# DLRM tower: embedding lookups, pairwise dot products and a three-layer MLP

A Trainium2 kernel in raw Bass, and a series of changes to it. Each change is traced through the code, then its result is given.

The kernel takes the batch in chunks of two 128-sample tiles and software-pipelines them: each pass over the list `ROUND` runs steps of the previous, the current and the next chunk, after a fill pass that starts the first. Six tables are looked up as one-hot matmuls and the other twenty fields are gathered by the Pool engine; the tensor engine turns both into `vecs`, forms Gram products, transposes the pairs and runs three dense layers. The vector engine builds one-hots, transposes Gram blocks into `inter` and computes the low halves of split operands, while the scalar engine evacuates most of PSUM and computes the high halves. The tensor, vector and scalar engines walk the same step list, and explicit semaphores such as `tr_ready`, `tr_evac`, `gram_ready`, `gram_evac`, `samples_up` and `tower_evac` carry every dependency between engines. The sync queue loads ids, dense inputs, the six looked-up tables and the weights of the first two layers, the tables and weights through the two `staged` buffers.

## The inputs

The reference program's inputs, by name, type and shape:

~~~text
r_dense_x: float32 [2048, 128]
ids: int32 [2048, 26]
tbl_0: float32 [1250, 128]
tbl_1: float32 [125000, 128]
tbl_2: float32 [1000, 128]
tbl_3: float32 [1000, 128]
tbl_4: float32 [1250, 128]
tbl_5: float32 [12500, 128]
tbl_6: float32 [12500, 128]
tbl_7: float32 [1000, 128]
tbl_8: float32 [12500, 128]
tbl_9: float32 [1000, 128]
tbl_10: float32 [1000, 128]
tbl_11: float32 [1000, 128]
tbl_12: float32 [1250, 128]
tbl_13: float32 [1250, 128]
tbl_14: float32 [12500, 128]
tbl_15: float32 [1250, 128]
tbl_16: float32 [12500, 128]
tbl_17: float32 [1250, 128]
tbl_18: float32 [1000, 128]
tbl_19: float32 [1250, 128]
tbl_20: float32 [1250, 128]
tbl_21: float32 [1000, 128]
tbl_22: float32 [1000, 128]
tbl_23: float32 [12500, 128]
tbl_24: float32 [1250, 128]
tbl_25: float32 [1000, 128]
W_top1: float32 [479, 512]
b_top1: float32 [512]
W_top2: float32 [512, 256]
b_top2: float32 [256]
W_top3: float32 [256, 1]
~~~

## The kernel

This version passes the check below.

~~~python
from contextlib import ExitStack
from itertools import product
import numpy as np
import concourse.bass as bass
from concourse import mybir
F32 = mybir.dt.float32
F32R = mybir.dt.float32r
I32 = mybir.dt.int32
ALU = mybir.AluOpType
ACT = mybir.ActivationFunctionType
P = 128
FIELDS = 26
VECS = FIELDS + 1
SLOT = 32
PER_MM = P // SLOT
QS = P // PER_MM
TILES_PER_CHUNK = 2
FGROUP = 4
LOOKED_UP = [2, 3, 7, 9, 10, 18]
GROUPS = [[0, 4, 8, 12], [1, 6, 11, 16], [5, 13, 21], [14, 20, 26], [15, 17, 19], [22, 23, 24, 25]]
GATHERED = [f for group in GROUPS for f in group if f < FIELDS]
assert sorted(GATHERED + LOOKED_UP) == list(range(FIELDS))
BANK = 512
PAIRS = FIELDS * VECS // 2
FIRST_PAIR = [f * (f - 1) // 2 for f in range(VECS)]
GRAM_M = P - SLOT + FIELDS
GRAM_Q = 8
def dlrm_tower(nc, x, ids, lookup_ids, tables, w1, b1, w2, b2, w3, y):
    B, D = x.shape
    T = B // P
    CHUNKS = T // TILES_PER_CHUNK
    H1, H2 = w1.shape[1], w2.shape[1]
    M1, M2 = H1 // P, H2 // P
    NCOL = TILES_PER_CHUNK * P
    SQ = TILES_PER_CHUNK * QS
    PAIR_CHUNKS = [(c, min(P, PAIRS - c)) for c in range(0, PAIRS, P)]
    K1 = len(PAIR_CHUNKS) + 1
    ROWS = tables[LOOKED_UP[0]].shape[0]
    KT = -(-ROWS // P)
    KP = ROWS // KT
    assert all(tables[f].shape[0] == ROWS == KT * KP for f in LOOKED_UP)
    NL = len(LOOKED_UP)
    ONEHOTS = NL // 2
    assert NL == 2 * ONEHOTS
    x_v = x.rearrange("(p t) d -> p t d", t=T)
    ids_v = ids.rearrange("(p t) f -> p t f", t=T)
    y_v = y.rearrange("(p t) o -> p (t o)", t=T)
    with ExitStack() as ctx:
        def sb(name, shape, dt=F32):
            return ctx.enter_context(nc.sbuf_tensor(name, shape, dt))
        def ps(name, shape):
            return ctx.enter_context(nc.psum_tensor(name, shape, F32))
        def sem(name):
            return ctx.enter_context(nc.semaphore(name))
        idx = [sb(f"idx{s}", [P, FIELDS], I32) for s in range(2)]
        rows = [sb(f"rows{s}", [P, len(GATHERED) + 1, D]) for s in range(2)]
        place = {f: n for n, f in enumerate(GATHERED + [FIELDS])}
        vecs = sb("vecs", [P, TILES_PER_CHUNK, QS, PER_MM, SLOT])
        staged = [sb(f"staged{b}", [P, KT * D]) for b in range(2)]
        table_hi = sb("table_hi", [KP, NL, KT, D], F32R)
        table_lo = sb("table_lo", [KP, NL, KT, D], F32R)
        row_no_i = sb("row_no_i", [KP, KT], I32)
        row_no = sb("row_no", [KP, KT])
        ids_bc = [sb(f"ids_bc{h}", [KP, ONEHOTS, NCOL], I32) for h in range(2)]
        onehot = sb("onehot", [KP, ONEHOTS, KT, NCOL], F32R)
        gram = sb("gram", [P, FIELDS, TILES_PER_CHUNK, QS])
        inter = sb("inter", [P, TILES_PER_CHUNK, FIRST_PAIR[-1] + SLOT])
        pairs_hi = sb("pairs_hi", [P, len(PAIR_CHUNKS), NCOL], F32R)
        pairs_lo = sb("pairs_lo", [P, len(PAIR_CHUNKS), NCOL], F32R)
        dense_next = sb("dense_next", [P, NCOL])
        dense_hi = sb("dense_hi", [P, NCOL], F32R)
        dense_lo = sb("dense_lo", [P, NCOL], F32R)
        hid1 = [sb(f"hid1_{b}", [P, NCOL]) for b in range(2)]
        hid1_hi = sb("hid1_hi", [P, M1, NCOL], F32R)
        hid1_lo = sb("hid1_lo", [P, M1, NCOL], F32R)
        hid2 = sb("hid2", [P, M2, NCOL])
        w1_hi = sb("w1_hi", [P, K1, H1], F32R)
        w1_lo = sb("w1_lo", [P, K1, H1], F32R)
        w2_hi = sb("w2_hi", [P, M1, H2], F32R)
        w2_lo = sb("w2_lo", [P, M1, H2], F32R)
        w3_sb = sb("w3_sb", [P, M2])
        b1_sb = sb("b1_sb", [P, M1])
        b2_sb = sb("b2_sb", [P, M2])
        y_sb = sb("y_sb", [P, T])
        ident = sb("ident", [P, P])
        tr_ps = [ps(f"tr_ps{b}", [P, FGROUP, P]) for b in range(2)]
        gram_ps = [ps(f"gram_ps{b}", [P, 2, BANK]) for b in range(2)]
        tower_ps = [ps(f"tower_ps{b}", [P, BANK]) for b in range(2)]
        weights_loaded = sem("weights_loaded")
        staged_loaded = [sem(f"staged_loaded{b}") for b in range(2)]
        staged_hi = sem("staged_hi")
        staged_split = sem("staged_split")
        hi_ready = sem("hi_ready")
        hid1_split = sem("hid1_split")
        row_no_done = sem("row_no_done")
        row_no_ready = sem("row_no_ready")
        ids_bc_loaded = [sem(f"ids_bc_loaded{h}") for h in range(2)]
        onehot_ready = [sem(f"onehot_ready{n}") for n in range(ONEHOTS)]
        idx_loaded = [sem(f"idx_loaded{s}") for s in range(2)]
        rows_loaded = [[sem(f"rows_loaded{s}_{g}") for g in range(len(GROUPS))] for s in range(2)]
        dense_loaded = [sem(f"dense_loaded{s}") for s in range(2)]
        ident_zeroed = sem("ident_zeroed")
        ident_ready = sem("ident_ready")
        pads_ready = sem("pads_ready")
        samples_up = [sem(f"samples_up{s}") for s in range(TILES_PER_CHUNK)]
        dense_ready = sem("dense_ready")
        tr_ready = sem("tr_ready")
        tr_evac = sem("tr_evac")
        gram_ready = sem("gram_ready")
        gram_evac = [sem(f"gram_evac{b}") for b in range(2)]
        tower_ready = sem("tower_ready")
        tower_evac = [sem(f"tower_evac{b}") for b in range(2)]
        y_stored = sem("y_stored")
        pool_gate = sem("pool_gate")
        pe_gate = sem("pe_gate")
        NG = len(GROUPS)
        TRS = NL + TILES_PER_CHUNK * NG
        GR = QS // GRAM_Q
        GRS = TILES_PER_CHUNK * GR
        SPLITS = 1 + len(PAIR_CHUNKS)
        def between(a, b):
            out, used = [], 0
            for n, step in enumerate(a):
                out.append(step)
                until = len(b) * (n + 1) // len(a)
                out += b[used:until]
                used = until
            return out + b[used:]
        N_P = len(PAIR_CHUNKS)
        S0, S1, S2, H0, H1 = 18, 4, 10, 20, 24
        def of(chunk, stage, *counts):
            return [(chunk, stage, *at) for at in product(*counts)]
        rows_of = lambda s: of(0, "rows", [s], range(NG))
        grams_of = lambda s: of(0, "gram", [s], range(GR))
        samples_of = lambda s: of(0, "samples", [s], range(1, VECS))
        onehots_of = lambda h: of(1, "onehots", [h], range(ONEHOTS), range(KT))
        before = lambda steps: [(chunk - 1, *step) for chunk, *step in steps]
        lookups = of(1, "lookup", range(NL))
        pairs, layer1s = of(-1, "pairs", range(N_P)), of(-1, "layer1", range(M1))
        layer2s, layer3s = of(-1, "layer2", range(M2)), of(-1, "layer3", range(TILES_PER_CHUNK))
        ROUND = (between(between(before(lookups[ONEHOTS:]), rows_of(0)[:3]) + between(rows_of(0)[3:], pairs[:2]),
                         between(before(onehots_of(1)[H1:]), before(samples_of(1)[S2:])))
                 + between(between(grams_of(0), pairs[2:] + layer1s[:3]), onehots_of(0)[:H0])
                 + between(layer1s[3:] + between(rows_of(1)[:-1], layer2s), onehots_of(0)[H0:] + samples_of(0)[:S0])
                 + rows_of(1)[-1:] + layer3s
                 + between(grams_of(1), samples_of(0)[S0:])
                 + of(0, "dense") + samples_of(1)[:S1]
                 + between(lookups[:ONEHOTS], between(onehots_of(1)[:H1], samples_of(1)[S1:S2])))
        FILL = []
        for n in range(ONEHOTS):
            FILL += of(1, "onehots", [0], [n], range(KT)) + of(1, "split", [n])
        for n in range(ONEHOTS):
            FILL += of(1, "lookup", [n]) + of(1, "onehots", [1], [n], range(KT)) + of(1, "split", [ONEHOTS + n])
        TR_USE = {tuple(at): n for n, at in enumerate(
            [at for ahead in (1, 0) for chunk, *at in ROUND if chunk == ahead and at[0] in ("lookup", "rows")])}
        assert len(TR_USE) == TRS and all(TR_USE["lookup", n] < TR_USE["rows", 0, NG - 1] for n in range(NL))
        AT_P = 0
        AT_1 = AT_P + N_P
        AT_2 = AT_1 + M1
        AT_3 = AT_2 + M2
        USES = AT_3 + 1
        assert USES % 2 == 0 and TRS % 2 == 0 and GRS % 2 == 0
        def chunks_of_w1(c, n):
            return [(w1_hi[0:n, c, :], w1_lo[0:n, c, :], w1[c * P:c * P + n, :])]
        pair_rows = [chunks_of_w1(c, size)[0] for c, (at, size) in enumerate(PAIR_CHUNKS)]
        dense_rows = (w1_hi[:, K1 - 1, :], w1_lo[:, K1 - 1, :], w1[PAIRS:PAIRS + D, :])
        LOADS = [[(table_hi[:, n].rearrange("p k d -> p (k d)"), table_lo[:, n].rearrange("p k d -> p (k d)"),
                   tables[f].rearrange("(p k) d -> p (k d)", k=KT))] for n, f in enumerate(LOOKED_UP)]
        w1_parts = pair_rows + [dense_rows]
        LOADS += [w1_parts[c:c + 2] for c in range(0, K1, 2)]
        LOADS += [[(w2_hi[:, c, :], w2_lo[:, c, :], w2[c * P:(c + 1) * P, :]) for c in range(M1)]]
        def staged_at(load):
            at = 0
            for hi, lo, src in LOADS[load]:
                rows_, cols = src.shape
                yield staged[load % 2][0:rows_, at:at + cols], hi, lo, src
                at += cols
        def staged_count(load):
            return 16 * sum(len(LOADS[n]) for n in range(load % 2, load + 1, 2))
        def gathered(g, chunks):
            return 16 * len([f for f in GROUPS[g] if f < FIELDS]) * chunks
        def transposed(s, chunks):
            return TRS * (chunks - 1) + TR_USE["rows", s, NG - 1] + 1
        def lookup_out(n):
            return tr_ps[TR_USE["lookup", n] % 2][:, 0:TILES_PER_CHUNK, :]
        block = ctx.enter_context(nc.Block())
        @block.sync
        def _(sp):
            def load_ids_bc(h, chunk):
                sp.dma_start(ids_bc[h][:], lookup_ids[h * ONEHOTS:(h + 1) * ONEHOTS, bass.ds(chunk * NCOL, NCOL)]
                             .unsqueeze(0).to_broadcast([KP, ONEHOTS, NCOL])).then_inc(ids_bc_loaded[h], 16)
            def load_next_ids_bc(h, chunk):
                sp.wait_ge(onehot_ready[ONEHOTS - 1], 2 * chunk - 1 + h)
                load_ids_bc(h, chunk)
            def load_idx(s, i):
                t = bass.ds(i * TILES_PER_CHUNK + s, 1)
                sp.dma_start(idx[s][:], ids_v[:, t, :].rearrange("p a f -> p (a f)")).then_inc(idx_loaded[s], 16)
            def load_dense(s, i):
                t = bass.ds(i * TILES_PER_CHUNK + s, 1)
                sp.dma_start(rows[s][:, place[FIELDS], :],
                             x_v[:, t, :].rearrange("p a d -> p (a d)")).then_inc(dense_loaded[s], 16)
            def load_tiles(i):
                for s in range(TILES_PER_CHUNK):
                    sp.wait_ge(tr_ready, transposed(s, i))
                    load_idx(s, i)
                    load_dense(s, i)
            load_idx(0, 0)
            load_ids_bc(0, 0)
            for n in range(len(LOADS)):
                if n >= 2:
                    sp.wait_ge(staged_split, n - 1)
                for dst, _, _, src in staged_at(n):
                    sp.dma_start(dst, src).then_inc(staged_loaded[n % 2], 16)
                if n == 1:
                    for s in range(TILES_PER_CHUNK):
                        if s > 0:
                            load_idx(s, 0)
                        load_dense(s, 0)
                    load_ids_bc(1, 0)
                if n == NL:
                    load_next_ids_bc(0, 1)
            with sp.Fori(1, CHUNKS - 1) as i:
                load_next_ids_bc(1, i)
                load_tiles(i)
                load_next_ids_bc(0, i + 1)
            load_next_ids_bc(1, CHUNKS - 1)
            load_tiles(CHUNKS - 1)
            for b in range(2):
                sp.wait_ge(tower_evac[b], CHUNKS * USES // 2 + 1)
            sp.dma_start(y_v, y_sb[:]).then_inc(y_stored, 16)
            sp.wait_ge(y_stored, 16)
        @block.gpsimd
        def _(pool):
            pool.memset(ident[:], 0.0).then_inc(ident_zeroed, 1)
            pool.wait_ge(ident_zeroed, 1)
            pool.affine_select(out=ident[:], in_=ident[:], compare_op=ALU.not_equal, fill=1.0, base=0,
                               pattern=[[-1, P]], channel_multiplier=1).then_inc(ident_ready, 1)
            pool.iota(row_no_i[:], pattern=[[1, KT]], base=0, channel_multiplier=KT).then_inc(row_no_done, 1)
            def gather_tile(i, s, first=False):
                if not first:
                    pool.wait_ge(tr_ready, transposed(s, i))
                pool.wait_ge(idx_loaded[s], 16 * i + 16)
                pool.sem_inc(pool_gate)
                for g, group in enumerate(GROUPS):
                    for f in group:
                        if f < FIELDS:
                            pool.indirect_dma_start(
                                out=rows[s][:, place[f], :], out_offset=None, in_=tables[f][:, :],
                                in_offset=bass.IndirectOffsetOnAxis(ap=idx[s][:, f:f + 1], axis=0),
                            ).then_inc(rows_loaded[s][g], 16)
            for s in range(TILES_PER_CHUNK):
                gather_tile(0, s, first=True)
            with pool.Fori(1, CHUNKS) as i:
                for s in range(TILES_PER_CHUNK):
                    gather_tile(i, s)
        @block.tensor
        def _(pe):
            pe.wait_ge(ident_ready, 1)
            def look_up(i, n, first=False):
                pe.wait_ge(tr_evac, TRS * i + TR_USE["lookup", n] + 1)
                pe.wait_ge(onehot_ready[n % ONEHOTS], 2 * i + n // ONEHOTS + 1)
                if first:
                    pe.wait_ge(staged_split, n + 1)
                products = [(part, k) for part in (table_hi, table_lo) for k in range(KT)]
                for part, k in products:
                    last = nc.tensor.matmul(lookup_out(n), part[:, n, k, :], onehot[:, n % ONEHOTS, k, :],
                                            start=(part, k) == products[0], stop=(part, k) == products[-1])
                last.then_inc(tr_ready, 1)
            def transpose_rows(i, s, g):
                group = GROUPS[g]
                n = TR_USE["rows", s, g]
                pe.wait_ge(rows_loaded[s][g], gathered(g, i + 1))
                if FIELDS in group:
                    pe.wait_ge(dense_loaded[s], 16 * (i + 1))
                pe.wait_ge(tr_evac, TRS * i + n + 1)
                for k, f in enumerate(group):
                    last = nc.tensor.transpose(tr_ps[n % 2][:, k, :], rows[s][:, place[f], :], ident[:])
                last.then_inc(tr_ready, 1)
            def gram_products(i, s, r):
                if r == 0:
                    pe.wait_ge(tr_evac, transposed(s, i + 1) + 2)
                n = s * GR + r
                pe.wait_ge(gram_evac[n % 2], 2 * (GRS // 2 * i + n // 2 + 1))
                for k in range(GRAM_Q):
                    q = r * GRAM_Q + k
                    o = gram_ps[n % 2][0:GRAM_M, k // 4, (k % 4) * PER_MM * FIELDS:(k % 4 + 1) * PER_MM * FIELDS]
                    last = nc.tensor.matmul(o, vecs[:, s, q, :, :].rearrange("p j f -> p (j f)")[:, 0:GRAM_M],
                                            vecs[:, s, q, :, 1:VECS], start=True, stop=True)
                last.then_inc(gram_ready, 1)
            def tower_bank(i, n):
                pe.wait_ge(tower_evac[n % 2], USES // 2 * i + n // 2 + 1)
                return tower_ps[n % 2]
            def tower_evacuated(i, n):
                for b in range(2):
                    pe.wait_ge(tower_evac[b], USES // 2 * i + (n + 1 - b) // 2 + 1)
            def pairs_up(i, c):
                at, size = PAIR_CHUNKS[c]
                done = next((f - 1 for f in range(1, VECS) if FIRST_PAIR[f] >= at + size), FIELDS)
                for up in samples_up:
                    pe.wait_ge(up, FIELDS * i + done + 1)
                o = tower_bank(i, AT_P + c)
                for s in range(TILES_PER_CHUNK):
                    last = nc.tensor.transpose(o[0:size, s * P:(s + 1) * P], inter[:, s, at:at + size], ident[:])
                last.then_inc(tower_ready, 1)
            def products(out, terms):
                for n, (w, x) in enumerate(terms):
                    last = nc.tensor.matmul(out, w, x, start=n == 0, stop=n == len(terms) - 1)
                last.then_inc(tower_ready, 1)
            def layer1(i, m):
                if m == 0:
                    pe.wait_ge(dense_ready, i + 1)
                    tower_evacuated(i, AT_1)
                o = tower_bank(i, AT_1 + m)
                terms = []
                for c, (at, size) in enumerate(PAIR_CHUNKS + [(PAIRS, D)]):
                    w_hi, w_lo = (w[0:size, c, m * P:(m + 1) * P] for w in (w1_hi, w1_lo))
                    x_hi, x_lo = ((pairs_hi[0:size, c, :], pairs_lo[0:size, c, :]) if at < PAIRS
                                  else (dense_hi[:], dense_lo[:]))
                    terms += [(w_hi, x_hi), (w_hi, x_lo), (w_lo, x_hi)]
                products(o[:, 0:NCOL], terms)
            def layer2(i, m):
                if m == 0:
                    pe.wait_ge(hid1_split, M1 * (i + 1) + 2)
                o = tower_bank(i, AT_2 + m)
                terms = []
                for c in range(M1):
                    w_hi, w_lo = (w[:, c, m * P:(m + 1) * P] for w in (w2_hi, w2_lo))
                    terms += [(w_hi, hid1_hi[:, c, :]), (w_hi, hid1_lo[:, c, :]), (w_lo, hid1_hi[:, c, :])]
                products(o[:, 0:NCOL], terms)
            def layer3(i, s):
                if s == 0:
                    tower_evacuated(i, AT_3)
                o = tower_bank(i, AT_3)
                for c in range(M2):
                    last = nc.tensor.matmul(o[:, s:s + 1], hid2[:, c, s * P:(s + 1) * P], w3_sb[:, c:c + 1],
                                            start=c == 0, stop=c == M2 - 1)
                if s == TILES_PER_CHUNK - 1:
                    last.then_inc(tower_ready, 1)
            stages = {"rows": transpose_rows, "gram": gram_products, "pairs": pairs_up,
                      "layer1": layer1, "layer2": layer2, "layer3": layer3}
            def take_round(i, chunks, first=False, steps=ROUND):
                for chunk, stage, *at in steps:
                    if chunk in chunks:
                        if stage == "lookup":
                            look_up(i + chunk, *at, first)
                        elif stage in stages:
                            stages[stage](i + chunk, *at)
            take_round(-1, [1], first=True, steps=FILL)
            take_round(0, [0, 1], first=True)
            pe.wait_ge(staged_split, len(LOADS))
            pe.wait_ge(weights_loaded, 16 * 3)
            with pe.Fori(1, CHUNKS - 1) as i:
                take_round(i, [-1, 0, 1])
            take_round(CHUNKS - 1, [-1, 0])
            take_round(CHUNKS, [-1])
        def evacuate(eng, copy, quads, relu=None, make_onehots=None, subtract=None):
            act_too = subtract is None
            def split_load(load):
                parts = list(staged_at(load))
                if act_too:
                    eng.wait_ge(staged_loaded[load % 2], staged_count(load))
                    for whole, hi, lo, _ in parts:
                        last = copy(hi, whole)
                    last.then_inc(staged_hi, 1)
                else:
                    eng.wait_ge(staged_hi, load + 1)
                    for whole, hi, lo, _ in parts:
                        last = subtract(lo, whole, hi)
                    last.then_inc(staged_split, 1)
            def evac_lookup(i, n):
                if act_too:
                    eng.wait_ge(tr_ready, TRS * i + TR_USE["lookup", n] + 1)
                    out = vecs[:, :, :, :, LOOKED_UP[n]].rearrange("p s q j -> p s j q")
                    src = lookup_out(n).rearrange("p s (j q) -> p s j q", j=PER_MM)
                    copy(out, src).then_inc(tr_evac, 1)
            def evac_rows(i, s, g):
                if not act_too:
                    return
                group = GROUPS[g]
                n = TR_USE["rows", s, g]
                step = group[1] - group[0]
                eng.wait_ge(tr_ready, TRS * i + n + 1)
                out = vecs[:, s, :, :, group[0]:group[-1] + 1:step].rearrange("p q j f -> p f j q")
                src = tr_ps[n % 2][:, 0:len(group), :].rearrange("p f (j q) -> p f j q", j=PER_MM)
                if group[-1] == FIELDS:
                    copy(dense_next[:, s * P:(s + 1) * P], tr_ps[n % 2][:, len(group) - 1, :])
                copy(out, src).then_inc(tr_evac, 1)
            def evac_gram(i, s, r, first):
                n = s * GR + r
                eng.wait_ge(gram_ready, GRS * i + n + 1)
                if r == 0 and not first:
                    eng.wait_ge(samples_up[s], FIELDS * i + 1)
                for j in quads:
                    quad = slice(j * SLOT, min((j + 1) * SLOT, GRAM_M))
                    src = gram_ps[n % 2][quad, :, 0:4 * PER_MM * FIELDS].rearrange(
                        "p b (k j f) -> p b k j f", k=4, j=PER_MM)[:, :, :, j, :]
                    out = gram[quad, :, s, r * GRAM_Q:(r + 1) * GRAM_Q].rearrange(
                        "p f (b k) -> p b k f", b=2)
                    last = copy(out, src)
                last.then_inc(gram_evac[n % 2], 1)
            def samples(i, s, f):
                if f == 1:
                    for b in range(2):
                        eng.wait_ge(gram_evac[b], 2 * (GRS // 2 * i + (s + 1) * GR // 2 + 1))
                eng.wait_ge(samples_up[s], FIELDS * i + f)
                nc.vector.transpose(inter[:, s, FIRST_PAIR[f]:FIRST_PAIR[f] + SLOT],
                                    gram[:, f - 1, s, :]).then_inc(samples_up[s], 1)
            def keep_dense(i):
                if act_too:
                    eng.wait_ge(tr_evac, TRS * (i + 1) + 2)
                    copy(dense_hi[:], dense_next[:]).then_inc(hi_ready, 1)
                else:
                    eng.wait_ge(hi_ready, SPLITS * i + 1)
                    subtract(dense_lo[:], dense_next[:], dense_hi[:]).then_inc(dense_ready, 1)
            def evac_tower(i, stage, at):
                n = {"pairs": AT_P, "layer1": AT_1, "layer2": AT_2, "layer3": AT_3}[stage] + at
                o = tower_ps[n % 2]
                if stage == "pairs":
                    size = PAIR_CHUNKS[at][1]
                    src = o[0:size, 0:NCOL]
                    hi, lo = (part[0:size, at, :] for part in (pairs_hi, pairs_lo))
                    if act_too:
                        eng.wait_ge(tower_ready, USES * i + n + 1)
                        copy(hi, src).then_inc(hi_ready, 1)
                    else:
                        eng.wait_ge(hi_ready, SPLITS * i + at + 2)
                        subtract(lo, src, hi).then_inc(tower_evac[n % 2], 1)
                    return
                if stage == "layer1":
                    bias = b1_sb[:, at:at + 1]
                    if act_too:
                        eng.wait_ge(tower_ready, USES * i + n + 1)
                        relu(hid1_hi[:, at, :], o[:, 0:NCOL], bias)
                        eng.wait_ge(hid1_split, M1 * i + at + 1)
                        relu(hid1[at % 2][:], o[:, 0:NCOL], bias).then_inc(tower_evac[n % 2], 1)
                    else:
                        eng.wait_ge(tower_evac[n % 2], USES // 2 * i + n // 2 + 2)
                        subtract(hid1_lo[:, at, :], hid1[at % 2][:], hid1_hi[:, at, :]).then_inc(hid1_split, 1)
                    return
                if not act_too:
                    return
                if stage == "layer2":
                    eng.wait_ge(tower_ready, USES * i + n + 1)
                    relu(hid2[:, at, :], o[:, 0:NCOL], b2_sb[:, at:at + 1]).then_inc(tower_evac[n % 2], 1)
                elif at == TILES_PER_CHUNK - 1:
                    eng.wait_ge(tower_ready, USES * i + AT_3 + 1)
                    copy(y_sb[:, bass.ds(i * TILES_PER_CHUNK, TILES_PER_CHUNK)],
                         tower_ps[AT_3 % 2][:, 0:TILES_PER_CHUNK]).then_inc(tower_evac[AT_3 % 2], 1)
            def take_round(i, chunks, first=False, steps=ROUND):
                weights = iter(range(NL, len(LOADS)) if first else [])
                for chunk, stage, *at in steps:
                    if chunk not in chunks:
                        continue
                    if stage == "rows":
                        evac_rows(i, *at)
                    elif stage == "gram":
                        evac_gram(i, *at, first)
                        if (load := next(weights, None)) is not None:
                            split_load(load)
                    elif stage == "split":
                        split_load(*at)
                    elif stage == "dense":
                        keep_dense(i)
                    elif stage == "lookup":
                        evac_lookup(i + chunk, *at)
                    elif stage not in ("samples", "onehots"):
                        evac_tower(i + chunk, stage, *at)
                    elif not act_too:
                        {"samples": samples, "onehots": make_onehots}[stage](i + chunk, *at)
            if act_too:
                for _ in range(2):
                    eng.sem_inc(tr_evac)
                for b in range(2):
                    eng.sem_inc(tower_evac[b])
            else:
                for s in range(TILES_PER_CHUNK):
                    eng.sem_inc(samples_up[s])
                eng.sem_inc(hid1_split)
                eng.sem_inc(hid1_split)
            for b in range(2):
                eng.sem_inc(gram_evac[b])
            take_round(-1, [1], steps=FILL)
            eng.wait_ge(pads_ready, 3)
            eng.wait_ge(weights_loaded, 16 * 3)
            take_round(0, [0, 1], first=True)
            with eng.Fori(1, CHUNKS - 1) as i:
                take_round(i, [-1, 0, 1])
            take_round(CHUNKS - 1, [-1, 0])
            take_round(CHUNKS, [-1])
        @block.vector
        def _(dve):
            def copy(o, a):
                return nc.vector.tensor_copy(o, a)
            for s in range(TILES_PER_CHUNK):
                nc.vector.memset(vecs[:, s, :, :, VECS:SLOT], 0.0).then_inc(pads_ready, 1)
            dve.wait_ge(pads_ready, TILES_PER_CHUNK)
            nc.vector.memset(gram[P - SLOT:P, :, :, :], 0.0).then_inc(pads_ready, 1)
            dve.wait_ge(row_no_done, 1)
            nc.vector.tensor_copy(row_no[:], row_no_i[:]).then_inc(row_no_ready, 1)
            dve.wait_ge(row_no_ready, 1)
            def make_onehots(i, h, o, k):
                if h == 1 and k == 0:
                    dve.wait_ge(tr_ready, TRS * i + TR_USE["lookup", o] + 1)
                if o == 0 and k == 0:
                    dve.wait_ge(ids_bc_loaded[h], 16 * (i + 1))
                made = nc.vector.tensor_scalar(onehot[:, o, k, :], ids_bc[h][:, o, :], row_no[:, k:k + 1], None,
                                               ALU.is_equal)
                if k == KT - 1:
                    made.then_inc(onehot_ready[o], 1)
            def subtract(o, a, b):
                return nc.vector.tensor_tensor(o, a, b.bitcast(F32), ALU.subtract)
            evacuate(dve, copy, [0], make_onehots=make_onehots, subtract=subtract)
        @block.scalar
        def _(act):
            with nc.allow_non_contiguous_dma(reason="biases and W_top3 one value per partition"):
                act.dma_start(w3_sb[:], w3.rearrange("(c p) o -> p (c o)", p=P)).then_inc(weights_loaded, 16)
                act.dma_start(b1_sb[:], b1.rearrange("(c p) -> p c", p=P)).then_inc(weights_loaded, 16)
                act.dma_start(b2_sb[:], b2.rearrange("(c p) -> p c", p=P)).then_inc(weights_loaded, 16)
            def copy(o, a):
                return nc.scalar.activation(o, a, ACT.Copy)
            def relu(o, a, bias):
                return nc.scalar.activation(o, a, ACT.Relu, bias=bias)
            evacuate(act, copy, [1, 2, 3], relu=relu)
def kernel(**inputs):
    import numpy as _np
    import concourse.bacc as _bacc
    from concourse import mybir as _mybir
    from concourse.bass_utils import run_bass_kernel_spmd as _run
    nc = _bacc.Bacc("TRN2", target_bir_lowering=False, num_devices=1)
    arrays, aps = {}, {}
    for name, a in inputs.items():
        a = _np.ascontiguousarray(a)
        arrays[f"in_{name}"] = a
        aps[name] = nc.dram_tensor(f"in_{name}", a.shape, _mybir.dt.from_np(a.dtype), kind="ExternalInput").ap()
    order = _np.ascontiguousarray(inputs["ids"]).reshape(P, -1, FIELDS)[:, :, LOOKED_UP].transpose(2, 1, 0)
    arrays["in_lookup_ids"] = _np.ascontiguousarray(order).reshape(len(LOOKED_UP), -1)
    lookup_ids = nc.dram_tensor("in_lookup_ids", arrays["in_lookup_ids"].shape, _mybir.dt.int32, kind="ExternalInput").ap()
    first_row = [a * FIELDS - a * (a - 1) // 2 for a in range(VECS)]
    rows = [first_row[a] + f - a - 1 for f in range(VECS) for a in range(f)]
    rows += range(PAIRS, PAIRS + P)
    arrays["in_W_top1"] = _np.ascontiguousarray(inputs["W_top1"])[rows]
    y = nc.dram_tensor("out_y", (inputs["ids"].shape[0], 1), _mybir.dt.float32, kind="ExternalOutput").ap()
    dlrm_tower(nc, aps["r_dense_x"], aps["ids"], lookup_ids, [aps[f"tbl_{f}"] for f in range(FIELDS)],
               aps["W_top1"], aps["b_top1"], aps["W_top2"], aps["b_top2"], aps["W_top3"], y)
    return _run(nc, [arrays], core_ids=[0]).results[0]["out_y"]
~~~

## The check

Each version is built for the chip and then run in the instruction-level simulator with its race detector on. The run must end, and the outputs must be finite and agree with the reference within bounds. A version can fail by a data race (a PSUM bank conflict among them), a semaphore race, a deadlock, NaN or inf, wrong values, a read of memory that it has not written, or a refusal by the build. The simulator fills memory that was never written with NaN and refuses most reads of bytes that still belong to an earlier tile.

## Change 1, to the kernel above

~~~diff
--- before.py
+++ after.py
@@ -192,19 +192,15 @@
             def load_next_ids_bc(h, chunk):
                 sp.wait_ge(onehot_ready[ONEHOTS - 1], 2 * chunk - 1 + h)
                 load_ids_bc(h, chunk)
-            def load_idx(s, i):
-                t = bass.ds(i * TILES_PER_CHUNK + s, 1)
-                sp.dma_start(idx[s][:], ids_v[:, t, :].rearrange("p a f -> p (a f)")).then_inc(idx_loaded[s], 16)
-            def load_dense(s, i):
-                t = bass.ds(i * TILES_PER_CHUNK + s, 1)
-                sp.dma_start(rows[s][:, place[FIELDS], :],
-                             x_v[:, t, :].rearrange("p a d -> p (a d)")).then_inc(dense_loaded[s], 16)
-            def load_tiles(i):
+            def load_tiles(i, first=False):
                 for s in range(TILES_PER_CHUNK):
-                    sp.wait_ge(tr_ready, transposed(s, i))
-                    load_idx(s, i)
-                    load_dense(s, i)
-            load_idx(0, 0)
+                    t = bass.ds(i * TILES_PER_CHUNK + s, 1)
+                    if not first:
+                        sp.wait_ge(tr_ready, transposed(s, i))
+                    sp.dma_start(idx[s][:], ids_v[:, t, :].rearrange("p a f -> p (a f)")).then_inc(idx_loaded[s], 16)
+                    sp.dma_start(rows[s][:, place[FIELDS], :],
+                                 x_v[:, t, :].rearrange("p a d -> p (a d)")).then_inc(dense_loaded[s], 16)
+            load_tiles(0, first=True)
             load_ids_bc(0, 0)
             for n in range(len(LOADS)):
                 if n >= 2:
@@ -212,10 +208,6 @@
                 for dst, _, _, src in staged_at(n):
                     sp.dma_start(dst, src).then_inc(staged_loaded[n % 2], 16)
                 if n == 1:
-                    for s in range(TILES_PER_CHUNK):
-                        if s > 0:
-                            load_idx(s, 0)
-                        load_dense(s, 0)
                     load_ids_bc(1, 0)
                 if n == NL:
                     load_next_ids_bc(0, 1)
~~~

The change merges `load_idx` and `load_dense` into `load_tiles`, and issues the first chunk's index and dense loads for both tiles ahead of the staged table loads. Two things are to be checked: whether `idx_loaded[s]` and `dense_loaded[s]` still gain exactly 16 per chunk, and whether every later write to `idx[s]` and the dense slot of `rows[s]` still waits for `transposed(s, i)`.

`load_tiles(0, first=True)` issues four DMAs: for s = 0 and 1, one into `idx[s]` and one into `rows[s][:, place[FIELDS], :]`, each adding 16 to its own semaphore. The removed lines issued the same four. Every later `load_tiles(i)` adds one pair per tile, so through chunk i each semaphore gains 16 * (i + 1). That is exactly what `pool.wait_ge(idx_loaded[s], 16 * i + 16)` and `pe.wait_ge(dense_loaded[s], 16 * (i + 1))` ask for.

Only the call with `first=True` skips the wait, and at chunk 0 nobody has used these buffers; the dense slot is number 20, while the gathers fill slots 0 to 19. For i of 1 or more, `sp.wait_ge(tr_ready, transposed(s, i))` stands before both DMAs. It asks for 18 * (i - 1) + 12 for tile 0 and 18 * (i - 1) + 18 for tile 1, the last transpose group of that tile in chunk i - 1.

The Trainium skill's TensorE page states that matmuls complete in program order, so group `[14, 20, 26]` has already read the dense slot. Every group also waited on `rows_loaded`, so the gathers have finished with `idx[s]`.

Verdict: it passes the check.

Result: the version passed the check.

## Change 2, on top of change 1

~~~diff
--- before.py
+++ after.py
@@ -138,19 +138,14 @@
         lookups = of(1, "lookup", range(NL))
         pairs, layer1s = of(-1, "pairs", range(N_P)), of(-1, "layer1", range(M1))
         layer2s, layer3s = of(-1, "layer2", range(M2)), of(-1, "layer3", range(TILES_PER_CHUNK))
-        ROUND = (between(between(before(lookups[ONEHOTS:]), rows_of(0)[:3]) + between(rows_of(0)[3:], pairs[:2]),
+        ROUND = (between(between(before(lookups[ONEHOTS:]), rows_of(0)),
                          between(before(onehots_of(1)[H1:]), before(samples_of(1)[S2:])))
-                 + between(between(grams_of(0), pairs[2:] + layer1s[:3]), onehots_of(0)[:H0])
-                 + between(layer1s[3:] + between(rows_of(1)[:-1], layer2s), onehots_of(0)[H0:] + samples_of(0)[:S0])
-                 + rows_of(1)[-1:] + layer3s
-                 + between(grams_of(1), samples_of(0)[S0:])
+                 + pairs
+                 + between(between(grams_of(0), layer1s), onehots_of(0)[:H0])
+                 + between(between(rows_of(1), layer2s), onehots_of(0)[H0:])
+                 + between(between(grams_of(1), layer3s), samples_of(0))
                  + of(0, "dense") + samples_of(1)[:S1]
                  + between(lookups[:ONEHOTS], between(onehots_of(1)[:H1], samples_of(1)[S1:S2])))
-        FILL = []
-        for n in range(ONEHOTS):
-            FILL += of(1, "onehots", [0], [n], range(KT)) + of(1, "split", [n])
-        for n in range(ONEHOTS):
-            FILL += of(1, "lookup", [n]) + of(1, "onehots", [1], [n], range(KT)) + of(1, "split", [ONEHOTS + n])
         TR_USE = {tuple(at): n for n, at in enumerate(
             [at for ahead in (1, 0) for chunk, *at in ROUND if chunk == ahead and at[0] in ("lookup", "rows")])}
         assert len(TR_USE) == TRS and all(TR_USE["lookup", n] < TR_USE["rows", 0, NG - 1] for n in range(NL))
@@ -228,6 +223,10 @@
             pool.affine_select(out=ident[:], in_=ident[:], compare_op=ALU.not_equal, fill=1.0, base=0,
                                pattern=[[-1, P]], channel_multiplier=1).then_inc(ident_ready, 1)
             pool.iota(row_no_i[:], pattern=[[1, KT]], base=0, channel_multiplier=KT).then_inc(row_no_done, 1)
+            for s in range(2):
+                pool.memset(vecs[:, s, :, :, VECS:SLOT], 0.0).then_inc(pads_ready, 1)
+            pool.wait_ge(pads_ready, TILES_PER_CHUNK)
+            pool.memset(gram[P - SLOT:P, :, :, :], 0.0).then_inc(pads_ready, 1)
             def gather_tile(i, s, first=False):
                 if not first:
                     pool.wait_ge(tr_ready, transposed(s, i))
@@ -286,10 +285,10 @@
                 for b in range(2):
                     pe.wait_ge(tower_evac[b], USES // 2 * i + (n + 1 - b) // 2 + 1)
             def pairs_up(i, c):
+                if c == 0:
+                    for up in samples_up:
+                        pe.wait_ge(up, FIELDS * (i + 1) + 1)
                 at, size = PAIR_CHUNKS[c]
-                done = next((f - 1 for f in range(1, VECS) if FIRST_PAIR[f] >= at + size), FIELDS)
-                for up in samples_up:
-                    pe.wait_ge(up, FIELDS * i + done + 1)
                 o = tower_bank(i, AT_P + c)
                 for s in range(TILES_PER_CHUNK):
                     last = nc.tensor.transpose(o[0:size, s * P:(s + 1) * P], inter[:, s, at:at + size], ident[:])
@@ -330,14 +329,14 @@
                     last.then_inc(tower_ready, 1)
             stages = {"rows": transpose_rows, "gram": gram_products, "pairs": pairs_up,
                       "layer1": layer1, "layer2": layer2, "layer3": layer3}
-            def take_round(i, chunks, first=False, steps=ROUND):
-                for chunk, stage, *at in steps:
+            def take_round(i, chunks, first=False):
+                for chunk, stage, *at in ROUND:
                     if chunk in chunks:
                         if stage == "lookup":
                             look_up(i + chunk, *at, first)
                         elif stage in stages:
                             stages[stage](i + chunk, *at)
-            take_round(-1, [1], first=True, steps=FILL)
+            take_round(-1, [1], first=True)
             take_round(0, [0, 1], first=True)
             pe.wait_ge(staged_split, len(LOADS))
             pe.wait_ge(weights_loaded, 16 * 3)
@@ -438,9 +437,9 @@
                     eng.wait_ge(tower_ready, USES * i + AT_3 + 1)
                     copy(y_sb[:, bass.ds(i * TILES_PER_CHUNK, TILES_PER_CHUNK)],
                          tower_ps[AT_3 % 2][:, 0:TILES_PER_CHUNK]).then_inc(tower_evac[AT_3 % 2], 1)
-            def take_round(i, chunks, first=False, steps=ROUND):
+            def take_round(i, chunks, fill=False, first=False):
                 weights = iter(range(NL, len(LOADS)) if first else [])
-                for chunk, stage, *at in steps:
+                for chunk, stage, *at in ROUND:
                     if chunk not in chunks:
                         continue
                     if stage == "rows":
@@ -449,11 +448,12 @@
                         evac_gram(i, *at, first)
                         if (load := next(weights, None)) is not None:
                             split_load(load)
-                    elif stage == "split":
-                        split_load(*at)
                     elif stage == "dense":
                         keep_dense(i)
                     elif stage == "lookup":
+                        if fill and at[0] == 0:
+                            for load in range(NL):
+                                split_load(load)
                         evac_lookup(i + chunk, *at)
                     elif stage not in ("samples", "onehots"):
                         evac_tower(i + chunk, stage, *at)
@@ -471,7 +471,7 @@
                 eng.sem_inc(hid1_split)
             for b in range(2):
                 eng.sem_inc(gram_evac[b])
-            take_round(-1, [1], steps=FILL)
+            take_round(-1, [1], fill=True)
             eng.wait_ge(pads_ready, 3)
             eng.wait_ge(weights_loaded, 16 * 3)
             take_round(0, [0, 1], first=True)
@@ -483,10 +483,6 @@
         def _(dve):
             def copy(o, a):
                 return nc.vector.tensor_copy(o, a)
-            for s in range(TILES_PER_CHUNK):
-                nc.vector.memset(vecs[:, s, :, :, VECS:SLOT], 0.0).then_inc(pads_ready, 1)
-            dve.wait_ge(pads_ready, TILES_PER_CHUNK)
-            nc.vector.memset(gram[P - SLOT:P, :, :, :], 0.0).then_inc(pads_ready, 1)
             dve.wait_ge(row_no_done, 1)
             nc.vector.tensor_copy(row_no[:], row_no_i[:]).then_inc(row_no_ready, 1)
             dve.wait_ge(row_no_ready, 1)
~~~

The change reorders `ROUND`, drops `FILL` for a filtered first round, moves the pad memsets to the Pool engine and gives `pairs_up` one wait. Two things are to be checked: whether the waits on `staged_split`, `onehot_ready` and `tr_ready` in the first round can all be met in program order, and whether `pads_ready` orders the Pool memsets before every dependent access to `vecs` and `gram`.

The first round runs only the chunk-1 steps of `ROUND`. The vector engine meets all of `onehots_of(0)` first, waiting only on `ids_bc_loaded[0]`, and raises each `onehot_ready[o]` to 1. At lookup 0 it and the scalar engine run `split_load` 0 to 5. The sync queue reloads a staged buffer for n >= 2 after `staged_split` reaches n - 1, so the splits proceed to 6. Lookup n needs `onehot_ready[n]` at 1, `staged_split` at n + 1 and `tr_evac` at n + 1; two initial increments serve lookups 0 and 1, and evacuating lookup 0 serves lookup 2. The second one-hots wait for `tr_ready` at o + 1, which these lookups supply.

`pads_ready` now gets three increments, all from Pool memsets, so 3 means all are complete. The vector and scalar engines wait for it before round 0, hence before `evac_gram` and `samples`. Earlier copies into `vecs` touch columns 2, 3 and 7; the pads are 27 to 31. The tensor engine reads pads after `tr_evac` reaches 14, and the scalar engine passes 5 only after its pad wait.

The single wait of `pairs_up`, 26 * (i + 1) + 1, equals the initial increment plus every sample, and `pairs` follow the last samples. In later rounds the vector engine meets `pairs` before it rewrites `inter`, and a Gram step, which follows lookups 3 to 5, before it rewrites `onehot` for the next chunk.

Verdict: it passes the check.

Result: the version passed the check.

## Change 3, to the kernel above

~~~diff
--- before.py
+++ after.py
@@ -212,10 +212,6 @@
                 for dst, _, _, src in staged_at(n):
                     sp.dma_start(dst, src).then_inc(staged_loaded[n % 2], 16)
                 if n == 1:
-                    for s in range(TILES_PER_CHUNK):
-                        if s > 0:
-                            load_idx(s, 0)
-                        load_dense(s, 0)
                     load_ids_bc(1, 0)
                 if n == NL:
                     load_next_ids_bc(0, 1)
@@ -236,6 +232,10 @@
             pool.affine_select(out=ident[:], in_=ident[:], compare_op=ALU.not_equal, fill=1.0, base=0,
                                pattern=[[-1, P]], channel_multiplier=1).then_inc(ident_ready, 1)
             pool.iota(row_no_i[:], pattern=[[1, KT]], base=0, channel_multiplier=KT).then_inc(row_no_done, 1)
+            for s in range(2):
+                pool.memset(vecs[:, s, :, :, VECS:SLOT], 0.0).then_inc(pads_ready, 1)
+            pool.wait_ge(pads_ready, TILES_PER_CHUNK)
+            pool.memset(gram[P - SLOT:P, :, :, :], 0.0).then_inc(pads_ready, 1)
             def gather_tile(i, s, first=False):
                 if not first:
                     pool.wait_ge(tr_ready, transposed(s, i))
~~~

The change removes the first chunk's remaining index and dense loads from the sync queue and adds pad memsets of `vecs` and `gram` on the Pool engine. Two things are to be checked: whether `idx_loaded[1]` and `dense_loaded` can still reach the counts the first chunk waits for, and whether `pads_ready` at 3 still means every memset of `vecs` and `gram` has finished.

After the removal `load_idx(0, 0)` is the only index or dense load that the sync queue issues before its `Fori` loop. `dense_loaded[0]` stays 0, while the transposes of `[14, 20, 26]` wait for 16. That group is use 9, so `tr_ready` stops at 9, and the queue's next load of the slot stands behind `sp.wait_ge(tr_ready, transposed(s, i))`, which is 12 for tile 0. Each side waits for the other. `idx_loaded[1]` stays 0 in the same way. This fault needs the lookups and three row groups to run first.

The vector engine still opens with `nc.vector.memset(vecs[:, s, :, :, VECS:SLOT], 0.0)` for s = 0 and 1, with no wait before it. The Pool engine now writes the same columns 27 to 31. Its only wait before that is `pool.wait_ge(ident_zeroed, 1)`, which Pool itself raises. No semaphore orders one engine's memset of `vecs` against the other's, so the two writes to `vecs` are unordered: a data race at the head of both streams, met long before the missing loads matter.

Both writers store 0.0, so on a chip these pad bytes would be unharmed. `pads_ready` now receives six increments, and 3 no longer proves that every memset has finished.

Verdict: it fails with a data race.

Result: the version failed with a data race.

~~~text
RaceCondition: Single-core race (core 0)
WRITE(vecs) without proper synchronization with prior op WRITE(vecs) which is DVE instruction #1, but this WRITE is only synchronized with DVE instructions through #0.
Prior Instruction I-1622 : DVE Memset out=[dt.float32@vecs_set+27:[[8192, 128], [32, 128], [1, 5]]] mode=Const constant=0  update:S[pads_ready]++1
Current Instruction I-159 :  PL Memset out=[dt.float32@vecs_set+27:[[8192, 128], [32, 128], [1, 5]]] mode=Const constant=0  update:S[pads_ready]++1
~~~

## Change 4, on top of change 2

~~~diff
--- before.py
+++ after.py
@@ -125,9 +125,9 @@
                 until = len(b) * (n + 1) // len(a)
                 out += b[used:until]
                 used = until
-            return out + b[used:]
+            return out
         N_P = len(PAIR_CHUNKS)
-        S0, S1, S2, H0, H1 = 18, 4, 10, 20, 24
+        S1, S2, H0, H1 = 8, 16, 16, 24
         def of(chunk, stage, *counts):
             return [(chunk, stage, *at) for at in product(*counts)]
         rows_of = lambda s: of(0, "rows", [s], range(NG))
@@ -146,9 +146,6 @@
                  + between(between(grams_of(1), layer3s), samples_of(0))
                  + of(0, "dense") + samples_of(1)[:S1]
                  + between(lookups[:ONEHOTS], between(onehots_of(1)[:H1], samples_of(1)[S1:S2])))
-        TR_USE = {tuple(at): n for n, at in enumerate(
-            [at for ahead in (1, 0) for chunk, *at in ROUND if chunk == ahead and at[0] in ("lookup", "rows")])}
-        assert len(TR_USE) == TRS and all(TR_USE["lookup", n] < TR_USE["rows", 0, NG - 1] for n in range(NL))
         AT_P = 0
         AT_1 = AT_P + N_P
         AT_2 = AT_1 + M1
@@ -175,9 +172,9 @@
         def gathered(g, chunks):
             return 16 * len([f for f in GROUPS[g] if f < FIELDS]) * chunks
         def transposed(s, chunks):
-            return TRS * (chunks - 1) + TR_USE["rows", s, NG - 1] + 1
+            return TRS * (chunks - 1) + NL + (s + 1) * NG
         def lookup_out(n):
-            return tr_ps[TR_USE["lookup", n] % 2][:, 0:TILES_PER_CHUNK, :]
+            return tr_ps[n % 2][:, 0:TILES_PER_CHUNK, :]
         block = ctx.enter_context(nc.Block())
         @block.sync
         def _(sp):
@@ -248,7 +245,7 @@
         def _(pe):
             pe.wait_ge(ident_ready, 1)
             def look_up(i, n, first=False):
-                pe.wait_ge(tr_evac, TRS * i + TR_USE["lookup", n] + 1)
+                pe.wait_ge(tr_evac, TRS * i + n + 1)
                 pe.wait_ge(onehot_ready[n % ONEHOTS], 2 * i + n // ONEHOTS + 1)
                 if first:
                     pe.wait_ge(staged_split, n + 1)
@@ -259,7 +256,7 @@
                 last.then_inc(tr_ready, 1)
             def transpose_rows(i, s, g):
                 group = GROUPS[g]
-                n = TR_USE["rows", s, g]
+                n = NL + s * NG + g
                 pe.wait_ge(rows_loaded[s][g], gathered(g, i + 1))
                 if FIELDS in group:
                     pe.wait_ge(dense_loaded[s], 16 * (i + 1))
@@ -269,7 +266,7 @@
                 last.then_inc(tr_ready, 1)
             def gram_products(i, s, r):
                 if r == 0:
-                    pe.wait_ge(tr_evac, transposed(s, i + 1) + 2)
+                    pe.wait_ge(tr_evac, TRS * i + NL + (s + 1) * NG + 2)
                 n = s * GR + r
                 pe.wait_ge(gram_evac[n % 2], 2 * (GRS // 2 * i + n // 2 + 1))
                 for k in range(GRAM_Q):
@@ -360,7 +357,7 @@
                     last.then_inc(staged_split, 1)
             def evac_lookup(i, n):
                 if act_too:
-                    eng.wait_ge(tr_ready, TRS * i + TR_USE["lookup", n] + 1)
+                    eng.wait_ge(tr_ready, TRS * i + n + 1)
                     out = vecs[:, :, :, :, LOOKED_UP[n]].rearrange("p s q j -> p s j q")
                     src = lookup_out(n).rearrange("p s (j q) -> p s j q", j=PER_MM)
                     copy(out, src).then_inc(tr_evac, 1)
@@ -368,7 +365,7 @@
                 if not act_too:
                     return
                 group = GROUPS[g]
-                n = TR_USE["rows", s, g]
+                n = NL + s * NG + g
                 step = group[1] - group[0]
                 eng.wait_ge(tr_ready, TRS * i + n + 1)
                 out = vecs[:, s, :, :, group[0]:group[-1] + 1:step].rearrange("p q j f -> p f j q")
@@ -488,7 +485,7 @@
             dve.wait_ge(row_no_ready, 1)
             def make_onehots(i, h, o, k):
                 if h == 1 and k == 0:
-                    dve.wait_ge(tr_ready, TRS * i + TR_USE["lookup", o] + 1)
+                    dve.wait_ge(tr_ready, TRS * i + o + 1)
                 if o == 0 and k == 0:
                     dve.wait_ge(ids_bc_loaded[h], 16 * (i + 1))
                 made = nc.vector.tensor_scalar(onehot[:, o, k, :], ids_bc[h][:, o, :], row_no[:, k:k + 1], None,
~~~

The change replaces the `TR_USE` numbering with fixed formulas, alters the split points, and drops the trailing `b[used:]` from `between`. Two things are to be checked: whether `between` still returns every step of `b` for all the lists `ROUND` passes it, including an empty `a`, and whether the fixed numbers match the order in which `ROUND` issues lookups and row transposes.

In `between`, a non-empty `a` ends with `until = len(b)`, so nothing of `b` remains and dropping `b[used:]` changes nothing. An empty `a` returns an empty list. `before(onehots_of(1)[H1:])` is empty when KT is at most 8, and then `before(samples_of(1)[S2:])` vanishes, leaving `samples_up[1]` short of what `pairs_up` awaits. Those are chunk -1 steps, first run in round 1.

The first segment of `ROUND` interleaves three lookups with six row groups: lookup 3, rows 0 and 1, lookup 4, rows 2 and 3, lookup 5, rows 4 and 5. The fixed numbers suppose lookups 3, 4 and 5 all come before the rows: rows (0, 0) gets n = 6, though it is issued fifth.

In round 0 the tensor engine has issued lookups 0 to 3, so `tr_ready` is 4. Evacuating them brings `tr_evac` to 2 + 4 = 6. `transpose_rows` for group 0 waits for `tr_evac` at 7. The scalar engine, in `evac_rows` for the same group, waits for `tr_ready` at 7. Neither moves. The vector engine waits in `evac_gram` for `gram_ready` at 1, which lies behind that transpose. This deadlock comes a round before the lost samples.

Verdict: it deadlocks.

Result: the version deadlocked.

~~~text
DeadlockException: Deadlock detected!
simulate(): machine quiescent with 37 timeline(s) still parked — deadlock:
  core 0 I-1686: parked on SemWait { wait: SyncWait { sync_type: semaphore, id: 138, ant_name: Some("gram_ready"), wait_mode: sem_ge_imm, wait_value: Some(1), wait_reg: None }, receive_overhead_ns: 7 }
  core 0 I-1688: parked on DeviceAcquire { device: Engine { engine: DVE, component: WAIT_STAGE }, role: OTHER, parts: DeviceParts { mask: 65535, mode: 0 } }
  core 0 I-1689: parked on DeviceAcquire { device: Engine { engine: DVE, component: WAIT_STAGE }, role: OTHER, parts: DeviceParts { mask: 65535, mode: 0 } }
  core 0 I-1691: parked on DeviceAcquire { device: Engine { engine: DVE, component: WAIT_STAGE }, role: OTHER, parts: DeviceParts { mask: 65535, mode: 0 } }
[cut]
~~~

## Change 5, on top of change 2

~~~diff
--- before.py
+++ after.py
@@ -127,7 +127,7 @@
                 used = until
             return out + b[used:]
         N_P = len(PAIR_CHUNKS)
-        S0, S1, S2, H0, H1 = 18, 4, 10, 20, 24
+        S1, S2, H0, H1 = 8, 16, 16, 24
         def of(chunk, stage, *counts):
             return [(chunk, stage, *at) for at in product(*counts)]
         rows_of = lambda s: of(0, "rows", [s], range(NG))
~~~

The change drops `S0` and moves the split points `S1`, `S2` and `H0`, which shifts samples and one-hot steps between segments of `ROUND`. Two things are to be checked: whether the new slices still cover every step exactly once, in order, with no remaining use of `S0`, and whether the waits of `pairs_up` and `evac_gram` on `samples_up` can still be met.

`ROUND` in the version it starts from slices with `S1`, `S2`, `H0` and `H1`; `S0` occurs nowhere in it. `samples_of(1)` is cut into `[:8]` after "dense", `[8:16]` among the lookups and `[16:]` at the head of the next round: 8 + 8 + 10 = 26 steps, in ascending f. `samples_of(0)` is uncut. `onehots_of(0)` is cut at 16 into two adjoining pieces and `onehots_of(1)` still at 24. `between` ends with `return out + b[used:]`, so it keeps every step of both lists, even when `a` is empty.

`samples_up[s]` starts at 1 and gains 26 per chunk. `pairs_up` waits for 26 * (i + 1) + 1 at c = 0; the last ten samples of tile 1 stand in the segment before `pairs`, so the vector engine issues them without needing any pair step. `evac_gram` at r == 0 waits for 26 * i + 1, all samples of the chunk before. For tile 1 these end in the first segment, ahead of `grams_of(1)`; for tile 0 they ended a round earlier. The first `[:8]` step, f = 1, still follows `grams_of(1)`, so its `gram_evac` wait is met as well.

Verdict: it passes the check.

Result: the version passed the check.

## Change 6, on top of change 2

~~~diff
--- before.py
+++ after.py
@@ -127,7 +127,7 @@
                 used = until
             return out + b[used:]
         N_P = len(PAIR_CHUNKS)
-        S0, S1, S2, H0, H1 = 18, 4, 10, 20, 24
+        S1, S2, H0, H1 = 8, 16, 16, 24
         def of(chunk, stage, *counts):
             return [(chunk, stage, *at) for at in product(*counts)]
         rows_of = lambda s: of(0, "rows", [s], range(NG))
@@ -285,10 +285,10 @@
                 for b in range(2):
                     pe.wait_ge(tower_evac[b], USES // 2 * i + (n + 1 - b) // 2 + 1)
             def pairs_up(i, c):
-                if c == 0:
-                    for up in samples_up:
-                        pe.wait_ge(up, FIELDS * (i + 1) + 1)
                 at, size = PAIR_CHUNKS[c]
+                done = next((f - 1 for f in range(1, VECS) if FIRST_PAIR[f] >= at + size), FIELDS)
+                for up in samples_up:
+                    pe.wait_ge(up, FIELDS * i + done + 1)
                 o = tower_bank(i, AT_P + c)
                 for s in range(TILES_PER_CHUNK):
                     last = nc.tensor.transpose(o[0:size, s * P:(s + 1) * P], inter[:, s, at:at + size], ident[:])
@@ -329,8 +329,8 @@
                     last.then_inc(tower_ready, 1)
             stages = {"rows": transpose_rows, "gram": gram_products, "pairs": pairs_up,
                       "layer1": layer1, "layer2": layer2, "layer3": layer3}
-            def take_round(i, chunks, first=False):
-                for chunk, stage, *at in ROUND:
+            def take_round(i, chunks, first=False, steps=ROUND):
+                for chunk, stage, *at in steps:
                     if chunk in chunks:
                         if stage == "lookup":
                             look_up(i + chunk, *at, first)
~~~

The change moves the split points of `ROUND`, makes `pairs_up` wait per pair chunk for only the samples it needs, and adds a `steps` argument to the tensor engine's `take_round`. Two things are to be checked: whether `done` covers every sample that writes the columns of `inter` being transposed, and whether the new slices still list each sample and one-hot step exactly once, in order.

Sample f writes 32 columns of `inter` from `FIRST_PAIR[f]` = f * (f - 1) / 2, and `samples_up[s]` reaches 26 * i + f + 1 when it finishes. For columns 0 to 127 the first f with `FIRST_PAIR[f] >= 128` is 17, at 136, so `done` is 16 and the wait is 26 * i + 17. For columns 128 to 255 it is 24, at 276, giving `done` 23. For 256 to 350 no f qualifies, since `FIRST_PAIR[26]` is 325, so `done` is 26. Every later sample starts beyond the columns being transposed.

`samples_of(1)` is cut into `[:8]`, `[8:16]` and, a round later, `[16:]`: 26 steps in order. `onehots_of(0)` is cut at 16 into two adjoining slices, and `between` returns `out + b[used:]`, so nothing is lost. The remaining samples of a chunk precede `pairs`, so all three waits can be met.

New samples overwrite `inter` only after the vector engine's last "pairs" step, whose `hi_ready` wait follows `tower_ready` of the transposes. The added `steps=ROUND` is a default that no call overrides, so the tensor engine walks the same list.

Verdict: it passes the check.

Result: the version passed the check.
